# A change to a kernel

A Trainium2 kernel in raw Bass. Each change is traced through the code before it is run; then its result is given, and at the end why.

## The inputs

From the reference program:

~~~python
kernel_name = 'mk_adj_resnorm_d2_adj_r2_251bb5'
~~~

The reference program's inputs, by name, type and shape:

~~~text
x: float32 [64, 128, 256]
adj: float32 [64, 128, 128]
L0_gnn_W: float32 [256, 512]
L1_gnn_W1: float32 [512, 256]
L1_gnn_b1: float32 [512]
L1_gnn_gamma: float32 [512]
L1_gnn_beta: float32 [512]
L1_gnn_W2: float32 [256, 512]
L1_gnn_b2: float32 [256]
~~~

## The kernel

This version passes the check below.

~~~python
import concourse.bass as bass
from concourse import mybir
from contextlib import ExitStack
def gnn_hypergraph_kernel(nc: bass.Bass, x: bass.AP, adj: bass.AP, gnn_w: bass.AP, w1: bass.AP,
                          b1: bass.AP, gamma: bass.AP, beta: bass.AP, w2: bass.AP, b2: bass.AP,
                          out: bass.AP):
    fp32 = mybir.dt.float32
    fp32r = mybir.dt.float32r
    bf16 = mybir.dt.bfloat16
    ALU = mybir.AluOpType
    ACT = mybir.ActivationFunctionType
    AX = mybir.AxisListType
    GRAPHS, P, D = x.shape
    HID = w1.shape[0]
    KD = D // P
    KH = HID // P
    PAIRS = GRAPHS // 2
    EPS_DEG = 1e-6
    EPS_LN = 1e-5
    TINY = 1.17549435e-38
    STAT = D + 2
    x_d = x.rearrange("(n g) p d -> n p g d", g=2)
    adj_d = adj.rearrange("(n g) p e -> n p g e", g=2)
    out_d = out.rearrange("(n g) p d -> n p g d", g=2)
    ctx = ExitStack()
    with ctx:
        def sb(name, shape, dt=fp32):
            return ctx.enter_context(nc.sbuf_tensor(name, shape, dt))
        def sem(name):
            return ctx.enter_context(nc.semaphore(name))
        ident = sb("ident", [P, P])
        ident_bf = sb("ident_bf", [P, P], bf16)
        ones_col = sb("ones_col", [P, 2])
        ones_bf = sb("ones_bf", [P, 2], bf16)
        hid_mean = sb("hid_mean", [P, P])
        minus_half = sb("minus_half", [P, 2])
        floors = sb("floors", [P, 4])
        w0_raw = sb("w0_raw", [P, D // P, 2 * D])
        w1_raw = sb("w1_raw", [P, KH, D])
        w2_raw = sb("w2_raw", [P, D // P, HID])
        wab = [sb(f"wab_{part}", [P, KD, 2 * D], fp32r) for part in ("high", "low")]
        w1t = [sb(f"w1t_{part}", [P, KD, HID], fp32r) for part in ("high", "low")]
        w2t = sb("w2t", [P, KH, D])
        w2g = sb("w2g", [P, KH, D + 2])
        w2c = [sb(f"w2c_{part}", [P, KH, D + 2], fp32r) for part in ("high", "low")]
        b1_col = sb("b1_col", [P, KH])
        gamma_col = sb("gamma_col", [P, KH])
        beta_col = sb("beta_col", [P, KH])
        beta_wide = sb("beta_wide", [P, KH, P])
        b2_rows = sb("b2_rows", [P, D])
        b2_half = sb("b2_half", [P, D])
        beta_w2 = sb("beta_w2", [P, D])
        x_sb = sb("x_sb", [P, 2, 2, D])
        adj_sb = sb("adj_sb", [P, 2, 2, P])
        hub_sb = sb("hub_sb", [P, 2, 2, P])
        sums = sb("sums", [P, 4])
        safe = sb("safe", [P, 4])
        recips = sb("recips", [P, 4])
        dn = sb("dn", [P, 2])
        picked = sb("picked", [P, 2, P])
        edges = sb("edges", [P, 2, P], bf16)
        adj_n = sb("adj_n", [P, 2, P])
        edges_dn = sb("edges_dn", [P, 2, P])
        adj_t = sb("adj_t", [P, 2, 2, P])
        edges_dn_t = sb("edges_dn_t", [P, 2, P])
        counts = sb("counts", [P, 2])
        be = sb("be", [P, 2])
        edges_be_t = sb("edges_be_t", [P, 2, P])
        g_sb = sb("g_sb", [P, 2, 2, P])
        x_t = [sb(f"x_t_{part}", [P, 2, KD, P], fp32r) for part in ("high", "low")]
        yb_sb = sb("yb_sb", [P, 2, D])
        pre1 = sb("pre1", [P, 2, D])
        stats1 = sb("stats1", [P, 2, 6])
        mv1 = sb("mv1", [P, 2, 2])
        veps1 = sb("veps1", [P, 2])
        rstd1 = sb("rstd1", [P, 2])
        x1 = sb("x1", [P, 2, D])
        x1_b2 = sb("x1_b2", [P, 2, 2, D])
        u_t = [sb(f"u_t_{part}", [P, KD, 2, P], fp32r) for part in ("high", "low")]
        h = sb("h", [P, KH, 2, P])
        h_split = [sb(f"h_{part}", [P, KH, 2, P], fp32r) for part in ("high", "low")]
        h_sq = sb("h_sq", [P, KH, 2, P])
        h_sq2 = sb("h_sq2", [P, KH // 2, 2, P])
        h_sq1 = sb("h_sq1", [P, 2, P])
        hsum = sb("hsum", [P, 2, 2])
        mean_sq = sb("mean_sq", [P, 2])
        var_h = sb("var_h", [P, 2])
        veps_h = sb("veps_h", [P, 2])
        rstd_h = sb("rstd_h", [P, 2])
        q_sb = sb("q_sb", [P, 2, D])
        pre2 = sb("pre2", [P, 2, D])
        stats2 = sb("stats2", [P, 2, 6])
        mv2 = sb("mv2", [P, 2, 2])
        veps2 = sb("veps2", [P, 2])
        rstd2 = sb("rstd2", [P, 2])
        shift2 = sb("shift2", [P, 2])
        out_sb = sb("out_sb", [P, 2, 2, D])
        bank = [ctx.enter_context(nc.psum_tensor(f"bank{i}", [P, 512], fp32)) for i in range(8)]
        ps_adj_t = bank[0][:, 0:2 * P]
        ps_edn_t = bank[0][:, 2 * P:4 * P]
        ps_edges_t = bank[1][:, 0:P].bitcast(bf16)
        ps_counts = bank[1][:, P:P + 2]
        ps_g = bank[1][:, 2 * P:4 * P]
        ps_x_t = bank[2]
        ps_y = [bank[3], bank[4]]
        ps_u_t = bank[5]
        ps_f = bank[5]
        ps_z = [bank[6], bank[7]]
        ps_q = [bank[6], bank[7]]
        s_w_in = [sem(f"w{i}_in") for i in range(3)]
        s_vectors_in = sem("vectors_in")
        s_consts = sem("consts")
        s_rows = sem("rows_ready")
        s_w_ps = [sem(f"w{i}_turned") for i in range(3)]
        s_w_hi = [sem(f"w{i}_high_ready") for i in range(3)]
        s_w_lo = [sem(f"w{i}_low_ready") for i in range(3)]
        s_w2t = sem("w2t_ready")
        s_w2g = sem("w2g_ready")
        s_beta_ps = sem("beta_in_psum")
        s_mean_ps = sem("mean_in_psum")
        s_beta_w2 = sem("beta_w2_ready")
        s_centred = sem("w2_centred")
        s_x_in = [sem(f"x_in{i}") for i in range(2)]
        s_adj_in = [sem(f"adj_in{i}") for i in range(2)]
        s_stored = [sem(f"stored{i}") for i in range(2)]
        s_sums = sem("sums_ready")
        s_safe = sem("safe_ready")
        s_recips = sem("recips_ready")
        s_dn = sem("dn_ready")
        s_prep = sem("prep_ready")
        s_adj_ps = sem("adj_transposed")
        s_adj_t = sem("adj_t_ready")
        s_edn_t = sem("edges_dn_t_ready")
        s_counts = sem("counts_ready")
        s_be = sem("be_ready")
        s_ebe_t = sem("edges_be_t_ready")
        s_g_ps = sem("g_in_psum")
        s_g = sem("g_ready")
        s_x_ps = sem("x_transposed")
        s_x_hi = sem("x_t_high_ready")
        s_x_t = sem("x_t_ready")
        s_y_ps = sem("y_in_psum")
        s_yb = sem("yb_ready")
        s_p_ps = sem("p_in_psum")
        s_pre1 = sem("pre1_ready")
        s_stats1 = sem("stats1_ready")
        s_mv1 = sem("mv1_ready")
        s_veps1 = sem("veps1_ready")
        s_rstd1 = sem("rstd1_ready")
        s_x1 = sem("x1_ready")
        s_x1_b2 = sem("x1_b2_ready")
        s_u_ps = sem("u_in_psum")
        s_u_hi = sem("u_t_high_ready")
        s_u_t = sem("u_t_ready")
        s_z_ps = sem("z_in_psum")
        s_h = sem("h_ready")
        s_h_hi = sem("h_high_ready")
        s_h_lo = sem("h_low_ready")
        s_h_sq = sem("h_sq_ready")
        s_h_sq2 = sem("h_sq2_ready")
        s_h_sq1 = sem("h_sq1_ready")
        s_q_ps = sem("q_in_psum")
        s_hsum = sem("hsum_ready")
        s_mean_sq = sem("mean_sq_ready")
        s_var_h = sem("var_h_ready")
        s_veps_h = sem("veps_h_ready")
        s_rstd_h = sem("rstd_h_ready")
        s_q = sem("q_ready")
        s_f_ps = sem("f_in_psum")
        s_pre2 = sem("pre2_ready")
        s_stats2 = sem("stats2_ready")
        s_mv2 = sem("mv2_ready")
        s_veps2 = sem("veps2_ready")
        s_rstd2 = sem("rstd2_ready")
        s_shift2 = sem("shift2_ready")
        s_out = sem("out_ready")
        HIGH, LOW = 0, 1
        PASSES = ((HIGH, HIGH), (HIGH, LOW), (LOW, HIGH))
        def nth(i, c, per=1, k=0):
            return 2 * per * i + (per * c + k + 1)
        def loads(i, c):
            return 16 * i + 16 * (c // 2 + 1)
        def run(eng, step, begin=0):
            for t in range(begin, 2):
                step(0, t)
            with eng.Fori(1, PAIRS // 2 - 2) as i:
                step(i, 0)
                step(i, 1)
            for t in range(PAIRS - 4, PAIRS + 2):
                step(0, t)
        def live(i, c):
            return not isinstance(i, int) or 0 <= c < PAIRS
        def later(i, c, least):
            return not isinstance(i, int) or c >= least
        block = ctx.enter_context(nc.Block())
        @block.sync
        def _(sp):
            def load_adj(i, c):
                slot = c % 2
                if later(i, c, 2):
                    sp.wait_ge(s_prep, nth(i, c - 2, 3, 2))
                sp.dma_start(adj_sb[:, slot], adj_d[2 * i + c]).then_inc(s_adj_in[slot], 16)
                for g in range(2):
                    row = adj_d[2 * i + c, 0:1, g, :].to_broadcast([P, P])
                    sp.dma_start(hub_sb[:, slot, g], row).then_inc(s_adj_in[slot], 16)
            def load_x(i, c):
                slot = c % 2
                if later(i, c, 2):
                    sp.wait_ge(s_pre1, nth(i, c - 2, 2, 1))
                sp.dma_start(x_sb[:, slot], x_d[2 * i + c]).then_inc(s_x_in[slot], 16)
            load_x(0, 0)
            sp.dma_start(w0_raw[:, :, :], gnn_w.rearrange("(b p) f -> p b f", p=P)).then_inc(s_w_in[0], 16)
            load_adj(0, 0)
            sp.dma_start(w1_raw[:, :, :], w1.rearrange("(b p) f -> p b f", p=P)).then_inc(s_w_in[1], 16)
            load_x(0, 1)
            load_adj(0, 1)
            with nc.allow_non_contiguous_dma(reason="three vectors of 512, once"):
                for col, vec in ((b1_col, b1), (gamma_col, gamma), (beta_col, beta)):
                    sp.dma_start(col[:, :], vec.rearrange("(k p) -> p k", p=P)).then_inc(s_vectors_in, 16)
            sp.dma_start(b2_rows[:, :], b2.rearrange("(a d) -> a d", a=1).to_broadcast([P, D])).then_inc(s_vectors_in, 16)
            sp.dma_start(w2_raw[:, :, :], w2.rearrange("(b p) f -> p b f", p=P)).then_inc(s_w_in[2], 16)
            load_adj(0, 2)
            def step(i, c):
                if live(i, c + 3):
                    load_adj(i, c + 3)
                if live(i, c - 2):
                    sp.wait_ge(s_out, nth(i, c - 2, 2, 1))
                    sp.dma_start(out_d[2 * i + (c - 2)], out_sb[:, c % 2]).then_inc(s_stored[c % 2], 16)
                if live(i, c + 2):
                    load_x(i, c + 2)
            run(sp, step)
            for slot in range(2):
                sp.wait_ge(s_stored[slot], 16 * (PAIRS // 2))
        @block.gpsimd
        def _(pool):
            nc.gpsimd.memset(ident[:, :], 0.0).then_inc(s_consts, 1)
            nc.gpsimd.memset(ident_bf[:, :], 0.0).then_inc(s_consts, 1)
            nc.gpsimd.memset(ones_col[:, :], 1.0).then_inc(s_consts, 1)
            nc.gpsimd.memset(ones_bf[:, :], 1.0).then_inc(s_consts, 1)
            nc.gpsimd.memset(hid_mean[:, :], 1.0 / HID).then_inc(s_consts, 1)
            nc.gpsimd.memset(minus_half[:, :], -0.5).then_inc(s_consts, 1)
            nc.gpsimd.memset(floors[:, 0:2], EPS_DEG).then_inc(s_consts, 1)
            nc.gpsimd.memset(floors[:, 2:4], TINY).then_inc(s_consts, 1)
            nc.gpsimd.memset(w2g[:, :, D:D + 2], 1.0).then_inc(s_consts, 1)
            pool.wait_ge(s_consts, 9)
            for m in (ident, ident_bf):
                nc.gpsimd.affine_select(out=m[:, :], in_=m[:, :], compare_op=ALU.not_equal, fill=1.0,
                                        base=0, pattern=[[-1, P]], channel_multiplier=1).then_inc(s_consts, 1)
            pool.wait_ge(s_consts, 11)
            pool.wait_ge(s_rows, 1)
            def inverse_root(i, c, rstd, veps, s_veps, s_rstd):
                pool.wait_ge(s_veps, nth(i, c))
                nc.gpsimd.tensor_tensor(rstd[:, :], veps[:, :], minus_half[:, :], ALU.pow).then_inc(s_rstd, 1)
            def step(i, c):
                if live(i, c - 2):
                    inverse_root(i, c - 2, rstd2, veps2, s_veps2, s_rstd2)
                if live(i, c - 1):
                    pool.wait_ge(s_h_sq, nth(i, c - 1, 2, 1))
                    nc.gpsimd.tensor_tensor(h_sq2[:, :], h_sq[:, 0:2], h_sq[:, 2:4], ALU.add).then_inc(s_h_sq2, 1)
                    pool.wait_ge(s_h_sq2, nth(i, c - 1))
                    nc.gpsimd.tensor_tensor(h_sq1[:, :], h_sq2[:, 0], h_sq2[:, 1], ALU.add).then_inc(s_h_sq1, 1)
                if live(i, c):
                    inverse_root(i, c, rstd1, veps1, s_veps1, s_rstd1)
                    pool.wait_ge(s_x1, nth(i, c, 2, 1))
                    if later(i, c, 2):
                        pool.wait_ge(s_pre2, nth(i, c - 2, 2, 1))
                    for g in range(2):
                        nc.gpsimd.tensor_tensor(x1_b2[:, c % 2, g], x1[:, g], b2_half[:, :], ALU.add)\
                            .then_inc(s_x1_b2, 1)
                if live(i, c - 1):
                    inverse_root(i, c - 1, rstd_h, veps_h, s_veps_h, s_rstd_h)
            run(pool, step)
        @block.scalar
        def _(act):
            def copy_adj_t(i, c):
                act.wait_ge(s_adj_ps, nth(i, c))
                nc.scalar.activation(adj_t[:, c % 2], ps_adj_t, ACT.Copy).then_inc(s_adj_t, 1)
                nc.scalar.activation(edges_dn_t[:, :], ps_edn_t, ACT.Copy).then_inc(s_edn_t, 1)
            def copy_x_t(i, c):
                act.wait_ge(s_x_ps, nth(i, c))
                nc.scalar.activation(x_t[HIGH][:, :], ps_x_t[:, :], ACT.Copy).then_inc(s_x_hi, 1)
            def high_parts(n, parts, banks):
                for k in range(KD):
                    act.wait_ge(s_w_ps[n], k + 1)
                    nc.scalar.activation(parts[HIGH][:, k], banks[k][:, :], ACT.Copy).then_inc(s_w_hi[n], 1)
            def step(i, c, first=False):
                if live(i, c - 1):
                    act.wait_ge(s_u_ps, nth(i, c - 1))
                    nc.scalar.activation(u_t[HIGH][:, :], ps_u_t[:, :], ACT.Copy).then_inc(s_u_hi, 1)
                if live(i, c):
                    for g in range(2):
                        act.wait_ge(s_y_ps, nth(i, c, 2, g))
                        nc.scalar.activation(yb_sb[:, g], ps_y[g][:, D:2 * D], ACT.Copy).then_inc(s_yb, 1)
                if first:
                    high_parts(1, w1t, ps_z)
                if live(i, c):
                    act.wait_ge(s_g_ps, nth(i, c))
                    nc.scalar.activation(g_sb[:, c % 2], ps_g, ACT.Copy).then_inc(s_g, 1)
                if live(i, c - 1):
                    for m in range(KH):
                        act.wait_ge(s_z_ps, nth(i, c - 1, KH, m | 1))
                        nc.scalar.activation(h[:, m], ps_z[m // 2][:, (m % 2) * 2 * P:(m % 2 + 1) * 2 * P],
                                             ACT.Relu, bias=b1_col[:, m:m + 1]).then_inc(s_h, 1)
                        if m % 2:
                            act.wait_ge(s_h, nth(i, c - 1, KH, m))
                            nc.scalar.activation(h_split[HIGH][:, m - 1:m + 1], h[:, m - 1:m + 1], ACT.Copy)\
                                .then_inc(s_h_hi, 1)
                if live(i, c + 1):
                    copy_x_t(i, c + 1)
                if live(i, c - 1):
                    for b in range(2):
                        nc.scalar.activation(h_sq[:, 2 * b:2 * b + 2], h[:, 2 * b:2 * b + 2], ACT.Square)\
                            .then_inc(s_h_sq, 1)
                if live(i, c + 1):
                    copy_adj_t(i, c + 1)
                if live(i, c - 2):
                    act.wait_ge(s_shift2, nth(i, c - 2))
                    if later(i, c - 2, 2):
                        act.wait_ge(s_stored[c % 2], loads(i, c - 4))
                    for g in range(2):
                        nc.scalar.activation(out_sb[:, c % 2, g], pre2[:, g], ACT.Identity, bias=shift2[:, g:g + 1],
                                             scale=rstd2[:, g:g + 1]).then_inc(s_out, 1)
            high_parts(0, wab, ps_y)
            copy_x_t(0, 0)
            copy_adj_t(0, 0)
            act.wait_ge(s_vectors_in, 16 * 4)
            step(0, 0, first=True)
            run(act, step, 1)
        @block.vector
        def _(dve):
            def low_part(parts, full, s_high, s_low, value):
                dve.wait_ge(s_high, value)
                nc.vector.tensor_tensor(parts[LOW][:, :], full, parts[HIGH][:, :].bitcast(fp32), ALU.subtract)\
                    .then_inc(s_low, 1)
            def low_parts(n, parts, banks):
                for k in range(KD):
                    dve.wait_ge(s_w_hi[n], k + 1)
                    nc.vector.tensor_tensor(parts[LOW][:, k], banks[k][:, :], parts[HIGH][:, k].bitcast(fp32),
                                            ALU.subtract).then_inc(s_w_lo[n], 1)
            def scale_w2():
                for j in range(2):
                    dve.wait_ge(s_w_ps[2], j + 1)
                    nc.vector.tensor_copy(w2t[:, 2 * j:2 * j + 2], bank[6 + j][:, :]).then_inc(s_w2t, 1)
                dve.wait_ge(s_w2t, 2)
                for k in range(KH):
                    nc.vector.tensor_scalar(w2g[:, k, 0:D], w2t[:, k, :], gamma_col[:, k:k + 1], None, ALU.mult)\
                        .then_inc(s_w2g, 1)
            def centre_w2():
                dve.wait_ge(s_beta_ps, 1)
                nc.vector.tensor_copy(beta_w2[:, :], bank[6][:, 0:D]).then_inc(s_beta_w2, 1)
                dve.wait_ge(s_mean_ps, 1)
                nc.vector.tensor_tensor(w2g[:, :, 0:D], w2g[:, :, 0:D],
                                        bank[7][:, 0:D].unsqueeze(1).to_broadcast([P, KH, D]), ALU.subtract)\
                    .then_inc(s_centred, 1)
                dve.wait_ge(s_centred, 1)
                dve.wait_ge(s_consts, 11)
                nc.vector.tensor_copy(w2c[HIGH][:, :], w2g[:, :]).then_inc(s_w_hi[2], 1)
                low_part(w2c, w2g[:, :], s_w_hi[2], s_w_lo[2], 1)
            def prepare(i, c):
                slot = c % 2
                a = adj_sb[:, slot]
                dve.wait_ge(s_adj_in[slot], 3 * loads(i, c))
                nc.vector.tensor_reduce(sums[:, 0:2], a, AX.X, ALU.add).then_inc(s_sums, 1)
                for g in range(2):
                    nc.vector.scalar_tensor_tensor(
                        out=picked[:, g], in0=adj_sb[:, slot, g], scalar=0.0, in1=hub_sb[:, slot, g],
                        op0=ALU.not_equal, op1=ALU.mult, accum_out=sums[:, 2 + g:3 + g]).then_inc(s_sums, 1)
                if later(i, c, 1):
                    dve.wait_ge(s_adj_ps, nth(i, c - 1))
                nc.vector.tensor_scalar(edges[:, :], a, 0.0, None, ALU.not_equal).then_inc(s_prep, 1)
                dve.wait_ge(s_sums, nth(i, c, 3, 2))
                nc.vector.tensor_tensor(safe[:, :], sums[:, :], floors[:, :], ALU.max).then_inc(s_safe, 1)
                dve.wait_ge(s_safe, nth(i, c))
                nc.vector.reciprocal(recips[:, :], safe[:, :]).then_inc(s_recips, 1)
                dve.wait_ge(s_recips, nth(i, c))
                nc.vector.scalar_tensor_tensor(out=dn[:, :], in0=sums[:, 2:4], scalar=0.0, in1=recips[:, 2:4],
                                               op0=ALU.is_gt, op1=ALU.mult).then_inc(s_dn, 1)
                nc.vector.tensor_tensor(adj_n[:, :], a, recips[:, 0:2].unsqueeze(2).to_broadcast([P, 2, P]),
                                        ALU.mult).then_inc(s_prep, 1)
                dve.wait_ge(s_dn, nth(i, c))
                nc.vector.tensor_tensor(edges_dn[:, :], edges[:, :], dn[:, :].unsqueeze(2).to_broadcast([P, 2, P]),
                                        ALU.mult).then_inc(s_prep, 1)
            def scale_edges(i, c):
                dve.wait_ge(s_adj_ps, nth(i, c))
                nc.vector.tensor_scalar(counts[:, :], ps_counts, 1.0, None, ALU.max).then_inc(s_counts, 1)
                dve.wait_ge(s_counts, nth(i, c))
                nc.vector.reciprocal(be[:, :], counts[:, :]).then_inc(s_be, 1)
                dve.wait_ge(s_be, nth(i, c))
                nc.vector.tensor_tensor(edges_be_t[:, :], ps_edges_t.rearrange("p (g e) -> p g e", g=2),
                                        be[:, :].unsqueeze(2).to_broadcast([P, 2, P]), ALU.mult)\
                    .then_inc(s_ebe_t, 1)
            def gather(i, c, pre, stats, s_pre, s_stats):
                for g in range(2):
                    dve.wait_ge(s_pre, nth(i, c, 2, g))
                    nc.vector.bn_stats(stats[:, g], pre[:, g]).then_inc(s_stats, 1)
                dve.wait_ge(s_stats, nth(i, c, 2, 1))
            def merge(i, c, stats, mv, veps, s_mv, s_veps):
                for g in range(2):
                    nc.vector.bn_aggr(mv[:, g], stats[:, g]).then_inc(s_mv, 1)
                dve.wait_ge(s_mv, nth(i, c, 2, 1))
                nc.vector.tensor_scalar(veps[:, :], mv[:, :, 1], EPS_LN, None, ALU.add).then_inc(s_veps, 1)
            def low_h(i, c, b):
                dve.wait_ge(s_h_hi, nth(i, c, 2, b))
                part = slice(2 * b, 2 * b + 2)
                nc.vector.tensor_tensor(h_split[LOW][:, part], h[:, part], h_split[HIGH][:, part].bitcast(fp32),
                                        ALU.subtract).then_inc(s_h_lo, 1)
            def step(i, c, first=False):
                if live(i, c - 1):
                    low_part(u_t, ps_u_t[:, :], s_u_hi, s_u_t, nth(i, c - 1))
                if first:
                    low_parts(1, w1t, ps_z)
                if live(i, c + 1):
                    prepare(i, c + 1)
                if live(i, c - 2):
                    dve.wait_ge(s_rstd_h, nth(i, c - 2))
                    for g in range(2):
                        nc.vector.scalar_tensor_tensor(
                            out=q_sb[:, g], in0=ps_q[g][:, 0:D], scalar=rstd_h[:, g:g + 1], in1=beta_w2[:, :],
                            op0=ALU.mult, op1=ALU.add).then_inc(s_q, 1)
                    dve.wait_ge(s_x1_b2, nth(i, c - 2, 2, 1))
                    dve.wait_ge(s_f_ps, nth(i, c - 2))
                    if later(i, c - 2, 1):
                        dve.wait_ge(s_out, nth(i, c - 3, 2, 1))
                    for g in range(2):
                        nc.vector.scalar_tensor_tensor(
                            out=pre2[:, g], in0=x1_b2[:, c % 2, g], scalar=2.0, in1=ps_f[:, g * D:(g + 1) * D],
                            op0=ALU.mult, op1=ALU.add).then_inc(s_pre2, 1)
                    gather(i, c - 2, pre2, stats2, s_pre2, s_stats2)
                if live(i, c - 1):
                    low_h(i, c - 1, 0)
                if first:
                    scale_w2()
                if live(i, c - 2):
                    merge(i, c - 2, stats2, mv2, veps2, s_mv2, s_veps2)
                if live(i, c):
                    dve.wait_ge(s_x_in[c % 2], loads(i, c))
                    for g in range(2):
                        dve.wait_ge(s_p_ps, nth(i, c, 2, g))
                        nc.vector.scalar_tensor_tensor(
                            out=pre1[:, g], in0=ps_y[g][:, 0:D], scalar=0.0, in1=x_sb[:, c % 2, g],
                            op0=ALU.max, op1=ALU.add).then_inc(s_pre1, 1)
                    gather(i, c, pre1, stats1, s_pre1, s_stats1)
                if live(i, c - 1):
                    low_h(i, c - 1, 1)
                if live(i, c + 1):
                    low_part(x_t, ps_x_t[:, :], s_x_hi, s_x_t, nth(i, c + 1))
                if live(i, c):
                    merge(i, c, stats1, mv1, veps1, s_mv1, s_veps1)
                if live(i, c + 1):
                    scale_edges(i, c + 1)
                if live(i, c - 2):
                    dve.wait_ge(s_rstd2, nth(i, c - 2))
                    nc.vector.scalar_tensor_tensor(out=shift2[:, :], in0=mv2[:, :, 0], scalar=-1.0, in1=rstd2[:, :],
                                                   op0=ALU.mult, op1=ALU.mult).then_inc(s_shift2, 1)
                if live(i, c):
                    dve.wait_ge(s_rstd1, nth(i, c))
                    if later(i, c, 1):
                        dve.wait_ge(s_x1_b2, nth(i, c - 1, 2, 1))
                    for g in range(2):
                        nc.vector.tensor_scalar(x1[:, g], pre1[:, g], mv1[:, g, 0:1], rstd1[:, g:g + 1],
                                                ALU.subtract, ALU.mult).then_inc(s_x1, 1)
                if first:
                    centre_w2()
                if live(i, c - 1):
                    dve.wait_ge(s_q_ps, nth(i, c - 1))
                    for g in range(2):
                        nc.vector.tensor_copy(hsum[:, g], ps_q[g][:, D:D + 3:2]).then_inc(s_hsum, 1)
                    dve.wait_ge(s_hsum, nth(i, c - 1, 2, 1))
                    nc.vector.scalar_tensor_tensor(out=mean_sq[:, :], in0=hsum[:, :, 0], scalar=1.0 / HID ** 2,
                                                   in1=hsum[:, :, 0], op0=ALU.mult, op1=ALU.mult).then_inc(s_mean_sq, 1)
                    dve.wait_ge(s_mean_sq, nth(i, c - 1))
                    nc.vector.scalar_tensor_tensor(out=var_h[:, :], in0=hsum[:, :, 1], scalar=1.0 / HID,
                                                   in1=mean_sq[:, :], op0=ALU.mult, op1=ALU.subtract).then_inc(s_var_h, 1)
                    dve.wait_ge(s_var_h, nth(i, c - 1))
                    nc.vector.tensor_scalar(veps_h[:, :], var_h[:, :], 0.0, EPS_LN, ALU.max, ALU.add).then_inc(s_veps_h, 1)
            dve.wait_ge(s_consts, 11)
            prepare(0, 0)
            low_parts(0, wab, ps_y)
            low_part(x_t, ps_x_t[:, :], s_x_hi, s_x_t, 1)
            scale_edges(0, 0)
            dve.wait_ge(s_vectors_in, 16 * 4)
            nc.vector.tensor_scalar(b2_half[:, :], b2_rows[:, :], 0.5, None, ALU.mult).then_inc(s_rows, 1)
            nc.vector.tensor_copy(beta_wide[:, :, :], beta_col[:, :].unsqueeze(2).to_broadcast([P, KH, P]))\
                .then_inc(s_rows, 1)
            step(0, 0, first=True)
            run(dve, step, 1)
        @block.tensor
        def _(pe):
            mm = nc.tensor.matmul
            pe.wait_ge(s_consts, 11)
            def turn_weights(n, jobs):
                pe.wait_ge(s_w_in[n], 16)
                for dst, blocks in jobs:
                    for b, src in enumerate(blocks):
                        last = nc.tensor.transpose(dst[:, b * P:(b + 1) * P], src, ident[:, :])
                    last.then_inc(s_w_ps[n], 1)
            def turn_w0():
                turn_weights(0, [(ps_y[k], [w0_raw[:, b, f * D + k * P:f * D + (k + 1) * P]
                                            for f in range(2) for b in range(D // P)]) for k in range(KD)])
            def turn_w1():
                turn_weights(1, [(ps_z[k], [w1_raw[:, b, k * P:(k + 1) * P] for b in range(KH)]) for k in range(KD)])
            def turn_w2():
                pe.wait_ge(s_w_lo[1], KD)
                turn_weights(2, [(ps_z[j], [w2_raw[:, b, k * P:(k + 1) * P] for k in (2 * j, 2 * j + 1)
                                            for b in range(D // P)]) for j in range(2)])
            def reduce_w2():
                pe.wait_ge(s_rows, 2)
                pe.wait_ge(s_w2g, KH)
                for k in range(KH):
                    last = mm(bank[6][:, 0:D], beta_wide[:, k, :], w2t[:, k, :], start=(k == 0), stop=(k == KH - 1))
                last.then_inc(s_beta_ps, 1)
                for k in range(KH):
                    last = mm(bank[7][:, 0:D], hid_mean[:, :], w2g[:, k, 0:D], start=(k == 0), stop=(k == KH - 1))
                last.then_inc(s_mean_ps, 1)
            def turn_x(i, c):
                slot = c % 2
                pe.wait_ge(s_x_in[slot], loads(i, c))
                if later(i, c, 1):
                    pe.wait_ge(s_x_t, nth(i, c - 1))
                for g in range(2):
                    for k in range(KD):
                        last = nc.tensor.transpose(ps_x_t[:, (g * KD + k) * P:(g * KD + k + 1) * P],
                                                   x_sb[:, slot, g, k * P:(k + 1) * P], ident[:, :])
                last.then_inc(s_x_ps, 1)
            def turn_adj(i, c):
                pe.wait_ge(s_prep, nth(i, c, 3, 2))
                if later(i, c, 1):
                    pe.wait_ge(s_adj_t, nth(i, c - 1))
                    pe.wait_ge(s_edn_t, nth(i, c - 1))
                    pe.wait_ge(s_g, nth(i, c - 1))
                for g in range(2):
                    nc.tensor.transpose(ps_adj_t[:, g * P:(g + 1) * P], adj_n[:, g], ident[:, :])
                    nc.tensor.transpose(ps_edn_t[:, g * P:(g + 1) * P], edges_dn[:, g], ident[:, :])
                    nc.tensor.transpose(ps_edges_t[:, g * P:(g + 1) * P], edges[:, g], ident_bf[:, :])
                    last = mm(ps_counts[:, g:g + 1], edges[:, g], ones_bf[:, 0:1], start=True, stop=True)
                last.then_inc(s_adj_ps, 1)
            def product(dst, blocks, left, right):
                for n, (a, b) in enumerate(PASSES):
                    for k in range(blocks):
                        last = mm(dst, left(a, k), right(b, k), start=(n == 0 and k == 0),
                                  stop=(n == len(PASSES) - 1 and k == blocks - 1))
                return last
            def step(i, c, first=False):
                if live(i, c):
                    pe.wait_ge(s_x_t, nth(i, c))
                    for g in range(2):
                        if later(i, c, 1):
                            pe.wait_ge(s_pre1, nth(i, c - 1, 2, g))
                        last = product(ps_y[g][:, :], KD, lambda a, k: x_t[a][:, g, k, :], lambda b, k: wab[b][:, k, :])
                        last.then_inc(s_y_ps, 1)
                if first:
                    turn_w1()
                if live(i, c - 2):
                    pe.wait_ge(s_u_t, nth(i, c - 1) if live(i, c - 1) else nth(i, c - 2))
                    for g in range(2):
                        pe.wait_ge(s_q, nth(i, c - 2, 2, g))
                        last = mm(ps_f[:, g * D:(g + 1) * D], g_sb[:, c % 2, g, :], q_sb[:, g, :],
                                  start=True, stop=True)
                    last.then_inc(s_f_ps, 1)
                if live(i, c):
                    pe.wait_ge(s_ebe_t, nth(i, c))
                    pe.wait_ge(s_edn_t, nth(i, c))
                    for g in range(2):
                        last = mm(ps_g[:, g * P:(g + 1) * P], edges_be_t[:, g, :], edges_dn_t[:, g, :],
                                  start=True, stop=True)
                    last.then_inc(s_g_ps, 1)
                if live(i, c - 1):
                    pe.wait_ge(s_u_t, nth(i, c - 1))
                    if later(i, c - 1, 1):
                        pe.wait_ge(s_q, nth(i, c - 2, 2, 1))
                    for m in range(KH):
                        last = product(ps_z[m // 2][:, (m % 2) * 2 * P:(m % 2 + 1) * 2 * P], KD,
                                       lambda a, k: w1t[a][:, k, m * P:(m + 1) * P], lambda b, k: u_t[b][:, k])
                        last.then_inc(s_z_ps, 1)
                if live(i, c):
                    pe.wait_ge(s_adj_t, nth(i, c))
                    for g in range(2):
                        pe.wait_ge(s_yb, nth(i, c, 2, g))
                        mm(ps_y[g][:, 0:D], adj_t[:, c % 2, g, :], yb_sb[:, g, :], start=False, stop=True,
                           skip_group_check=True)\
                            .then_inc(s_p_ps, 1)
                if live(i, c + 1):
                    turn_x(i, c + 1)
                    turn_adj(i, c + 1)
                if first:
                    turn_w2()
                if live(i, c - 1):
                    pe.wait_ge(s_h_lo, nth(i, c - 1, 2, 1))
                    for g in range(2):
                        product(ps_q[g][:, 0:D + 2], KH, lambda a, m: h_split[a][:, m, g, :],
                                lambda b, m: w2c[b][:, m, :])
                    pe.wait_ge(s_h_sq1, nth(i, c - 1))
                    for g in range(2):
                        last = mm(ps_q[g][:, STAT:STAT + 1], h_sq1[:, g, :], ones_col[:, 0:1], start=True, stop=True)
                    last.then_inc(s_q_ps, 1)
                if live(i, c):
                    pe.wait_ge(s_g, nth(i, c))
                    if later(i, c, 2):
                        pe.wait_ge(s_pre2, nth(i, c - 2, 2, 1))
                    for g in range(2):
                        pe.wait_ge(s_x1, nth(i, c, 2, g))
                        for k in range(KD):
                            last = mm(ps_u_t[:, (k * 2 + g) * P:(k * 2 + g + 1) * P], x1[:, g, k * P:(k + 1) * P],
                                      g_sb[:, c % 2, g, :], start=True, stop=True)
                    last.then_inc(s_u_ps, 1)
            turn_w0()
            turn_x(0, 0)
            turn_adj(0, 0)
            pe.wait_ge(s_w_lo[0], KD)
            step(0, 0, first=True)
            reduce_w2()
            pe.wait_ge(s_w_lo[2], 1)
            run(pe, step, 1)
_INS = ['x', 'adj', 'L0_gnn_W', 'L1_gnn_W1', 'L1_gnn_b1', 'L1_gnn_gamma', 'L1_gnn_beta', 'L1_gnn_W2', 'L1_gnn_b2']
_OUTS = [((64, 128, 256), 'float32')]
def kernel(**inputs):
    import numpy as _np
    import concourse.bacc as _bacc
    from concourse import mybir as _mybir
    from concourse.bass_utils import run_bass_kernel_spmd as _run
    nc = _bacc.Bacc("TRN2", target_bir_lowering=False, num_devices=1)
    arrays, args = {}, []
    for name in _INS:
        a = _np.ascontiguousarray(inputs[name])
        arrays[f"in_{name}_dram"] = a
        args.append(nc.dram_tensor(f"in_{name}_dram", a.shape, _mybir.dt.from_np(a.dtype), kind="ExternalInput").ap())
    for i, (shape, dtype) in enumerate(_OUTS):
        dt = _mybir.dt.from_np(_np.dtype(dtype))
        args.append(nc.dram_tensor(f"out_{i}_dram", shape, dt, kind="ExternalOutput").ap())
    gnn_hypergraph_kernel(nc, *args)
    r = _run(nc, [arrays], core_ids=[0])
    got = tuple(r.results[0][f"out_{i}_dram"] for i in range(len(_OUTS)))
    return got[0]
~~~

## The check

Each version is built for the chip and then run in the instruction-level simulator with its race detector on. The run must end, and the outputs must be finite and agree with the reference within bounds. A version can fail by a data race, a semaphore race, a deadlock, NaN or inf, wrong values, a read of memory that it has not written, or a refusal by the build. The simulator fills memory that was never written with NaN and refuses most reads of bytes that still belong to an earlier tile.

## Change 1, to the kernel above

~~~diff
--- before.py
+++ after.py
@@ -253,22 +253,25 @@
                 nc.gpsimd.tensor_tensor(rstd[:, :], veps[:, :], minus_half[:, :], ALU.pow).then_inc(s_rstd, 1)
             def step(i, c):
                 if live(i, c - 2):
+                    inverse_root(i, c - 2, rstd_h, veps_h, s_veps_h, s_rstd_h)
+                if live(i, c):
+                    inverse_root(i, c, rstd1, veps1, s_veps1, s_rstd1)
+                if live(i, c - 1):
+                    for b in range(2):
+                        pool.wait_ge(s_h_sq, nth(i, c - 1, 2, b))
+                        nc.gpsimd.tensor_tensor(h_sq2[:, b], h_sq[:, 2 * b], h_sq[:, 2 * b + 1], ALU.add)\
+                            .then_inc(s_h_sq2, 1)
+                    pool.wait_ge(s_h_sq2, nth(i, c - 1, 2, 1))
+                    nc.gpsimd.tensor_tensor(h_sq1[:, :], h_sq2[:, 0], h_sq2[:, 1], ALU.add).then_inc(s_h_sq1, 1)
+                if live(i, c - 2):
                     inverse_root(i, c - 2, rstd2, veps2, s_veps2, s_rstd2)
-                if live(i, c - 1):
-                    pool.wait_ge(s_h_sq, nth(i, c - 1, 2, 1))
-                    nc.gpsimd.tensor_tensor(h_sq2[:, :], h_sq[:, 0:2], h_sq[:, 2:4], ALU.add).then_inc(s_h_sq2, 1)
-                    pool.wait_ge(s_h_sq2, nth(i, c - 1))
-                    nc.gpsimd.tensor_tensor(h_sq1[:, :], h_sq2[:, 0], h_sq2[:, 1], ALU.add).then_inc(s_h_sq1, 1)
-                if live(i, c):
-                    inverse_root(i, c, rstd1, veps1, s_veps1, s_rstd1)
+                if live(i, c):
                     pool.wait_ge(s_x1, nth(i, c, 2, 1))
                     if later(i, c, 2):
                         pool.wait_ge(s_pre2, nth(i, c - 2, 2, 1))
                     for g in range(2):
                         nc.gpsimd.tensor_tensor(x1_b2[:, c % 2, g], x1[:, g], b2_half[:, :], ALU.add)\
                             .then_inc(s_x1_b2, 1)
-                if live(i, c - 1):
-                    inverse_root(i, c - 1, rstd_h, veps_h, s_veps_h, s_rstd_h)
             run(pool, step)
         @block.scalar
         def _(act):
@@ -305,13 +308,11 @@
                             act.wait_ge(s_h, nth(i, c - 1, KH, m))
                             nc.scalar.activation(h_split[HIGH][:, m - 1:m + 1], h[:, m - 1:m + 1], ACT.Copy)\
                                 .then_inc(s_h_hi, 1)
-                if live(i, c + 1):
-                    copy_x_t(i, c + 1)
-                if live(i, c - 1):
                     for b in range(2):
                         nc.scalar.activation(h_sq[:, 2 * b:2 * b + 2], h[:, 2 * b:2 * b + 2], ACT.Square)\
                             .then_inc(s_h_sq, 1)
                 if live(i, c + 1):
+                    copy_x_t(i, c + 1)
                     copy_adj_t(i, c + 1)
                 if live(i, c - 2):
                     act.wait_ge(s_shift2, nth(i, c - 2))
@@ -407,31 +408,16 @@
             def step(i, c, first=False):
                 if live(i, c - 1):
                     low_part(u_t, ps_u_t[:, :], s_u_hi, s_u_t, nth(i, c - 1))
+                if live(i, c - 2):
+                    dve.wait_ge(s_rstd_h, nth(i, c - 2))
+                    for g in range(2):
+                        nc.vector.scalar_tensor_tensor(
+                            out=q_sb[:, g], in0=ps_q[g][:, 0:D], scalar=rstd_h[:, g:g + 1], in1=beta_w2[:, :],
+                            op0=ALU.mult, op1=ALU.add).then_inc(s_q, 1)
                 if first:
                     low_parts(1, w1t, ps_z)
                 if live(i, c + 1):
                     prepare(i, c + 1)
-                if live(i, c - 2):
-                    dve.wait_ge(s_rstd_h, nth(i, c - 2))
-                    for g in range(2):
-                        nc.vector.scalar_tensor_tensor(
-                            out=q_sb[:, g], in0=ps_q[g][:, 0:D], scalar=rstd_h[:, g:g + 1], in1=beta_w2[:, :],
-                            op0=ALU.mult, op1=ALU.add).then_inc(s_q, 1)
-                    dve.wait_ge(s_x1_b2, nth(i, c - 2, 2, 1))
-                    dve.wait_ge(s_f_ps, nth(i, c - 2))
-                    if later(i, c - 2, 1):
-                        dve.wait_ge(s_out, nth(i, c - 3, 2, 1))
-                    for g in range(2):
-                        nc.vector.scalar_tensor_tensor(
-                            out=pre2[:, g], in0=x1_b2[:, c % 2, g], scalar=2.0, in1=ps_f[:, g * D:(g + 1) * D],
-                            op0=ALU.mult, op1=ALU.add).then_inc(s_pre2, 1)
-                    gather(i, c - 2, pre2, stats2, s_pre2, s_stats2)
-                if live(i, c - 1):
-                    low_h(i, c - 1, 0)
-                if first:
-                    scale_w2()
-                if live(i, c - 2):
-                    merge(i, c - 2, stats2, mv2, veps2, s_mv2, s_veps2)
                 if live(i, c):
                     dve.wait_ge(s_x_in[c % 2], loads(i, c))
                     for g in range(2):
@@ -441,24 +427,41 @@
                             op0=ALU.max, op1=ALU.add).then_inc(s_pre1, 1)
                     gather(i, c, pre1, stats1, s_pre1, s_stats1)
                 if live(i, c - 1):
+                    low_h(i, c - 1, 0)
+                if live(i, c):
+                    merge(i, c, stats1, mv1, veps1, s_mv1, s_veps1)
+                if first:
+                    scale_w2()
+                if live(i, c):
+                    dve.wait_ge(s_rstd1, nth(i, c))
+                    if later(i, c, 1):
+                        dve.wait_ge(s_x1_b2, nth(i, c - 1, 2, 1))
+                    for g in range(2):
+                        nc.vector.tensor_scalar(x1[:, g], pre1[:, g], mv1[:, g, 0:1], rstd1[:, g:g + 1],
+                                                ALU.subtract, ALU.mult).then_inc(s_x1, 1)
+                if live(i, c - 2):
+                    dve.wait_ge(s_x1_b2, nth(i, c - 2, 2, 1))
+                    dve.wait_ge(s_f_ps, nth(i, c - 2))
+                    if later(i, c - 2, 1):
+                        dve.wait_ge(s_out, nth(i, c - 3, 2, 1))
+                    for g in range(2):
+                        nc.vector.scalar_tensor_tensor(
+                            out=pre2[:, g], in0=x1_b2[:, c % 2, g], scalar=2.0, in1=ps_f[:, g * D:(g + 1) * D],
+                            op0=ALU.mult, op1=ALU.add).then_inc(s_pre2, 1)
+                if live(i, c - 1):
                     low_h(i, c - 1, 1)
+                if live(i, c - 2):
+                    gather(i, c - 2, pre2, stats2, s_pre2, s_stats2)
                 if live(i, c + 1):
                     low_part(x_t, ps_x_t[:, :], s_x_hi, s_x_t, nth(i, c + 1))
-                if live(i, c):
-                    merge(i, c, stats1, mv1, veps1, s_mv1, s_veps1)
+                if live(i, c - 2):
+                    merge(i, c - 2, stats2, mv2, veps2, s_mv2, s_veps2)
                 if live(i, c + 1):
                     scale_edges(i, c + 1)
                 if live(i, c - 2):
                     dve.wait_ge(s_rstd2, nth(i, c - 2))
                     nc.vector.scalar_tensor_tensor(out=shift2[:, :], in0=mv2[:, :, 0], scalar=-1.0, in1=rstd2[:, :],
                                                    op0=ALU.mult, op1=ALU.mult).then_inc(s_shift2, 1)
-                if live(i, c):
-                    dve.wait_ge(s_rstd1, nth(i, c))
-                    if later(i, c, 1):
-                        dve.wait_ge(s_x1_b2, nth(i, c - 1, 2, 1))
-                    for g in range(2):
-                        nc.vector.tensor_scalar(x1[:, g], pre1[:, g], mv1[:, g, 0:1], rstd1[:, g:g + 1],
-                                                ALU.subtract, ALU.mult).then_inc(s_x1, 1)
                 if first:
                     centre_w2()
                 if live(i, c - 1):
@@ -550,13 +553,6 @@
                         last.then_inc(s_y_ps, 1)
                 if first:
                     turn_w1()
-                if live(i, c - 2):
-                    pe.wait_ge(s_u_t, nth(i, c - 1) if live(i, c - 1) else nth(i, c - 2))
-                    for g in range(2):
-                        pe.wait_ge(s_q, nth(i, c - 2, 2, g))
-                        last = mm(ps_f[:, g * D:(g + 1) * D], g_sb[:, c % 2, g, :], q_sb[:, g, :],
-                                  start=True, stop=True)
-                    last.then_inc(s_f_ps, 1)
                 if live(i, c):
                     pe.wait_ge(s_ebe_t, nth(i, c))
                     pe.wait_ge(s_edn_t, nth(i, c))
@@ -564,6 +560,13 @@
                         last = mm(ps_g[:, g * P:(g + 1) * P], edges_be_t[:, g, :], edges_dn_t[:, g, :],
                                   start=True, stop=True)
                     last.then_inc(s_g_ps, 1)
+                if live(i, c):
+                    pe.wait_ge(s_adj_t, nth(i, c))
+                    for g in range(2):
+                        pe.wait_ge(s_yb, nth(i, c, 2, g))
+                        mm(ps_y[g][:, 0:D], adj_t[:, c % 2, g, :], yb_sb[:, g, :], start=False, stop=True,
+                           skip_group_check=True)\
+                            .then_inc(s_p_ps, 1)
                 if live(i, c - 1):
                     pe.wait_ge(s_u_t, nth(i, c - 1))
                     if later(i, c - 1, 1):
@@ -572,27 +575,27 @@
                         last = product(ps_z[m // 2][:, (m % 2) * 2 * P:(m % 2 + 1) * 2 * P], KD,
                                        lambda a, k: w1t[a][:, k, m * P:(m + 1) * P], lambda b, k: u_t[b][:, k])
                         last.then_inc(s_z_ps, 1)
-                if live(i, c):
-                    pe.wait_ge(s_adj_t, nth(i, c))
-                    for g in range(2):
-                        pe.wait_ge(s_yb, nth(i, c, 2, g))
-                        mm(ps_y[g][:, 0:D], adj_t[:, c % 2, g, :], yb_sb[:, g, :], start=False, stop=True,
-                           skip_group_check=True)\
-                            .then_inc(s_p_ps, 1)
+                if live(i, c - 2):
+                    pe.wait_ge(s_u_t, nth(i, c - 1) if live(i, c - 1) else nth(i, c - 2))
+                    for g in range(2):
+                        pe.wait_ge(s_q, nth(i, c - 2, 2, g))
+                        last = mm(ps_f[:, g * D:(g + 1) * D], g_sb[:, c % 2, g, :], q_sb[:, g, :],
+                                  start=True, stop=True)
+                    last.then_inc(s_f_ps, 1)
                 if live(i, c + 1):
                     turn_x(i, c + 1)
                     turn_adj(i, c + 1)
                 if first:
                     turn_w2()
                 if live(i, c - 1):
-                    pe.wait_ge(s_h_lo, nth(i, c - 1, 2, 1))
-                    for g in range(2):
-                        product(ps_q[g][:, 0:D + 2], KH, lambda a, m: h_split[a][:, m, g, :],
-                                lambda b, m: w2c[b][:, m, :])
-                    pe.wait_ge(s_h_sq1, nth(i, c - 1))
-                    for g in range(2):
-                        last = mm(ps_q[g][:, STAT:STAT + 1], h_sq1[:, g, :], ones_col[:, 0:1], start=True, stop=True)
-                    last.then_inc(s_q_ps, 1)
+                    pe.wait_ge(s_h_hi, nth(i, c - 1, 2, 1))
+                    for g in range(2):
+                        for n, (a, b) in enumerate(PASSES):
+                            if a == LOW:
+                                pe.wait_ge(s_h_lo, nth(i, c - 1, 2, 1))
+                            for m in range(KH):
+                                mm(ps_q[g][:, 0:D + 2], h_split[a][:, m, g, :], w2c[b][:, m, :],
+                                   start=(n == 0 and m == 0), stop=(n == len(PASSES) - 1 and m == KH - 1))
                 if live(i, c):
                     pe.wait_ge(s_g, nth(i, c))
                     if later(i, c, 2):
@@ -603,6 +606,11 @@
                             last = mm(ps_u_t[:, (k * 2 + g) * P:(k * 2 + g + 1) * P], x1[:, g, k * P:(k + 1) * P],
                                       g_sb[:, c % 2, g, :], start=True, stop=True)
                     last.then_inc(s_u_ps, 1)
+                if live(i, c - 1):
+                    pe.wait_ge(s_h_sq1, nth(i, c - 1))
+                    for g in range(2):
+                        last = mm(ps_q[g][:, STAT:STAT + 1], h_sq1[:, g, :], ones_col[:, 0:1], start=True, stop=True)
+                    last.then_inc(s_q_ps, 1)
             turn_w0()
             turn_x(0, 0)
             turn_adj(0, 0)
~~~

### Trace

1. Hunks in order.
- Pool `step`: new order is rstd_h(c-2), rstd1(c), h_sq2/h_sq1(c-1) with two `s_h_sq2` increments per pair, rstd2(c-2), x1_b2(c).
- ACT `step`: `h_sq` squares come right after the `h` loop, and `copy_x_t(c+1)` follows them.
- DVE `step`: `q_sb`(c-2) moves before `prepare`. `pre1`(c), `merge`(c) and `x1`(c) move ahead of `pre2`(c-2); gather, merge and `low_h` are interleaved anew.
- PE `step`, first part: the `ps_f`(c-2) product (bank 5, reads `g_sb` and `q_sb`) leaves its place before `ps_g`(c). The `ps_y` += adj product goes ahead of `ps_z`(c-1), and `ps_f`(c-2) now follows `ps_z`.
- PE `step`, second part: the `ps_q` product is written out with waits on `s_h_hi` and, for the LOW pass, `s_h_lo`. The STAT matmul and `s_q_ps` move after `ps_u_t`(c).

2. Pool counts. `s_h_sq2` now rises twice per pair, and `nth(i, c - 1, 2, 1)` for pair 0 is 2, for pair 1 is 4. Half b adds `h_sq[:, 2*b]` and `h_sq[:, 2*b+1]` after `s_h_sq` reaches 2*pair+b+1. The sum of four blocks is the same up to rounding. ACT rewrites `h_sq` for pair 1 only after `s_z_ps` of pair 1, which follows `s_q` of pair 0, hence rstd_h, `s_q_ps` and `s_h_sq1` of pair 0. Closed by `pe.wait_ge(s_q, nth(i, c - 2, 2, 1))`.

3. ACT squares. The `for b` loop stands beside `for m` under `if live(i, c - 1)`. At m=3 the wait on `s_h` asks for 4 per pair, so all of `h` is complete before the squares read it.

4. PE `ps_q` product. Could it overwrite banks 6 and 7 while ACT still reads `ps_z`? The second `s_h_hi` increment follows ACT's wait for all four `s_h`, so those reads are over. PASSES puts LOW on the left only in its third entry, and `pe.wait_ge(s_h_lo, nth(i, c - 1, 2, 1))` stands there. The start and stop flags match `product`. The later STAT matmul clears the bank's bits, but the group in columns 0 to D+1 has finished, and clearing bits leaves data intact, as the Trainium skill's PSUM page states. Only bank 5 is written in between.

5. Deadlock question, c=0. PE: y(0), turn_w1, g(0), p(0). DVE: low_parts(1), prepare(1), pre1(0), merge, then `scale_w2`, which needs turn_w2. That follows turn_x(1) and turn_adj(1), fed by s_x_t(0), s_prep(1), s_adj_t(0) and s_g(0), all available. Pool gives rstd1(0) first; x1(0) then releases u(0), and `centre_w2` is fed by `reduce_w2`. No cycle.

6. c=1. Pool computes rstd1(1) before waiting for squares. DVE gets x1(1), with x1_b2(0) done, and low_h(0,1). PE gets q(0), u(1), then STAT after h_sq1(0). DVE then forms veps_h(0). No cycle.

7. c=2. Pool rstd_h(0) feeds q_sb(0). PE runs y(2), g(2), p(2), z(1) after `s_q` = 2, then f(0). DVE x1(2) needs rstd1(2), given second by Pool, and x1_b2(1), already done. pre2(0) needs f_ps(0). Pool x1_b2(2) waits for pre2(0) after rstd2(0), whose veps2(0) comes from the DVE merge and needs nothing later from Pool. u(2) waits for pre2(0) and x1(2), then STAT(1). No cycle here or in the same steady pattern. The drain iterations only drop terms.

8. Small buffers whose accesses moved.
- `x1`(c) is written after `s_p_ps`(c), and p(c) follows u(c-1) on PE. The Trainium skill says MATMULs complete in program order, so u(c-1) has read the old `x1`.
- `q_sb`(c-2) is written after DVE waited on `s_f_ps` for c-3 in the preceding step.
- `rstd2`(c-2) depends on pre2(c-2), which waits `s_out` for c-3.
- Bank 5: f(c-2) waits `s_u_t`(c-1), and u(c) waits `s_pre2`(c-2).

9. `g_sb` has two slots. PE reads for f: `last = mm(ps_f[:, g * D:(g + 1) * D], g_sb[:, c % 2, g, :], q_sb[:, g, :],`, the slot of pair c-2. ACT writes: `nc.scalar.activation(g_sb[:, c % 2], ps_g, ACT.Copy)` for pair c, the same slot. Can the write come before the read is done? ACT's only new-pair wait is `act.wait_ge(s_g_ps, nth(i, c))`. Before the change f(c-2) stood ahead of the g(c) matmul that raises `s_g_ps`, so in-order matmul completion protected the read. Now g(c) comes first and f(c-2) follows p(c) and z(c-1).

10. Real numbers, c=2. PE finishes g(2) and raises `s_g_ps` to 3. ACT, already past yb(2), meets its wait for 3 and writes `g_sb[:, 0]` with pair 2. PE then has p(2), four z(1) products of six matmuls each, and f(0), which reads `g_sb[:, 0]` expecting pair 0.

11. Does another wait order them? ACT before the copy waits `s_u_ps`(1), `s_y_ps`(2) and `s_g_ps`(2), all raised by PE instructions ahead of f(0). None is `s_f_ps`. On the other side f(0) waits `s_u_t`(1) = 2 and `s_q` = 1, 2. ACT's part in `s_u_t` is u_hi(1), issued before the g copy. p(2) waits `s_yb`, also raised before it. PE's first later wait on `s_g`(2) is in turn_adj(3), after f(0). The write and read are unordered in both directions.

12. The same holds at every c from 2 to PAIRS-1 = 31, in the loop as well. The likely timing lets the copy win, so f would also use the wrong pair's matrix; those values are finite, so the numeric symptom is secondary. At c=32 and 33 no new g is copied.

13. Weighing: counts, group flags, operands and liveness close. The unordered pair on `g_sb[:, c % 2]` between ACT's write for pair c and PE's read for pair c-2 stands on every schedule and first arises at pair 2. With the race detector on, the forecast is a data race, ahead of any comparison of values.

Verdict before the run: it fails with a data race (chance of passing: 2 in 100).

### Result

The version failed with a data race.

~~~text
RaceCondition: Single-core race (core 0)
READ(g_sb) without proper synchronization with prior op WRITE(g_sb) which is Activation instruction #32, but this READ is only synchronized with Activation instructions through #31.
Prior Instruction I-435 : ACT Activation wait:S[g_in_psum]>=R[Activation_tmp_432] out=[dt.float32@g_sb_set:[[512, 128], [1, 256]]] in=[dt.float32@bank1_set+256:[[512, 128], [1, 256]], 0, 1, 0] func=ActivationFunctionType.Copy  update:S[g_ready]++1
Current Instruction I-1619 :  PE Matmult wait:S[q_ready]>=R[PE_tmp_1616] out=[dt.float32@bank5_set:[[512, 128], [1, 256]]] in=[dt.float32@q_sb_set:[[512, 128], [1, 256]], dt.float32@g_sb_set:[[512, 128], [1, 128]]] start_tensor_calc=True stop_tensor_calc=True tile_size=(128, 128) tile_position=(0, 0) 
~~~

## Trying a fix

Step 9 found this fault, and steps 10 and 11 show its order. ACT's I-435 is the `g_sb` write waiting on `g_in_psum`; PE's I-1619 is the f matmul, waiting on `q_ready` and synchronised with Activation only through #31, not #32. The copy needs a wait for `s_f_ps` of pair c-2.

~~~diff
--- before.py
+++ after.py
@@ -299,4 +299,6 @@
                 if live(i, c):
                     act.wait_ge(s_g_ps, nth(i, c))
+                    if later(i, c, 2):
+                        act.wait_ge(s_f_ps, nth(i, c - 2))
                     nc.scalar.activation(g_sb[:, c % 2], ps_g, ACT.Copy).then_inc(s_g, 1)
                 if live(i, c - 1):
~~~

`s_f_ps` rises once per pair on the last f matmul, so c=2 waits for 1 and the copy follows both reads of its slot. The risk is a deadlock. f(c-2) needs p(c), z(c-1), `s_u_t` and `s_q`; ACT's share, `u_t` and `yb_sb`, is issued before the new wait, and `turn_adj(c+1)` needs `s_g` only after f. The other moved buffers recount as ordered, so a hidden second fault is the smaller risk. Chance of passing: 92 in 100.

The patched version passed the check.

The run confirms that the `s_f_ps` wait closes the race without a deadlock; the patched version was not run on a chip. It cures the fault and keeps the changed PE order. It gives up an overlap: ACT's ReLUs for pair c-1 stand behind the wait, so they cannot start until all of z(c-1) and f(c-2) are done. Moving the wait and copy after the `h` loop, an untried place, would spare that.

## Why change 1 failed

The rule that decides the case is the Trainium skill's TensorE page: MATMULs start and complete in program order. Before the change, the `ps_f` reads of pair c-2 stood ahead of the `ps_g` matmuls of pair c, so the `s_g_ps` increment that releases ACT's copy also vouched for those reads.

A chip could be harmed too: engines run independently, so `ps_f` could use the matrix of the wrong pair or a partly overwritten one (not run).

The trace in hindsight. The forecast was right. Step 9 decided it and step 11 confirmed it by checking the waits on both sides. One phrase in step 9 is false: "ACT's only new-pair wait is `act.wait_ge(s_g_ps, nth(i, c))`". ACT also waits `s_y_ps` of pair c for both graphs in the same step, as step 11 then lists; both increments precede `ps_f` of c-2, so the finding stands. The numbers recount: `nth(0, 2)` is 3, each z product has 3 passes times 2 blocks, or six matmuls, and PAIRS is 32. Step 12's likely timing, with the copy winning, agrees with the message, which gives the write as the prior instruction and the read as the current one. The patched version passed, so the check found no second fault behind the race, in line with the liveness and buffer checks of steps 5 to 8.

To carry over. When a matmul group is moved later past the one whose semaphore releases a writer on another engine, check which old reads of the reused slot that semaphore was also vouching for. Here, with two slots, the read of pair c-2 could stay ahead of `ps_g` of pair c, or the copy could wait for a signal that comes after that read, such as `s_f_ps`.
